# A change to a kernel

A Trainium2 kernel in raw Bass for eight cores. Each change is traced through the code before it is run; then its result is given, and at the end why.

## The inputs

The reference program's inputs, by name, type and shape, before any split over the cores:

~~~text
L0_attn_x: float32 [8, 2048, 1024]
L0_attn_Wq: float32 [1024, 1024]
L0_attn_Wk: float32 [1024, 1024]
L0_attn_Wv: float32 [1024, 1024]
L0_attn_Wo: float32 [1024, 1024]
L0_ffn_W1: float32 [4096, 1024]
L0_ffn_b1: float32 [4096]
L0_ffn_W2: float32 [1024, 4096]
L0_ffn_b2: float32 [1024]
L1_attn_Wq: float32 [1024, 1024]
L1_attn_bq: float32 [1024]
L1_attn_Wk: float32 [1024, 1024]
L1_attn_bk: float32 [1024]
L1_attn_Wv: float32 [1024, 1024]
L1_attn_bv: float32 [1024]
L1_attn_Wo: float32 [1024, 1024]
L1_attn_bo: float32 [1024]
L1_attn_U: float32 [64, 32]
L1_attn_V: float32 [64, 32]
L1_ffn_router_w: float32 [8, 1024]
L1_ffn_w_gate: float32 [8, 1024, 4096]
L1_ffn_w_up: float32 [8, 1024, 4096]
L1_ffn_w_down: float32 [8, 4096, 1024]
~~~

## The kernel

This version passes the check below. Parts that the changes do not touch are left out, as marked.

~~~python
import contextlib
import numpy as np
import concourse.bass as bass
import concourse.mybir as mybir
from concourse.bass_utils import run_bass_kernel_spmd
from concourse.bass_core_rust import IndirectOffsetOnAxis
F32 = mybir.dt.float32
BF16 = mybir.dt.bfloat16
I32 = mybir.dt.int32
AF = mybir.ActivationFunctionType
ALU = mybir.AluOpType
AX = mybir.AxisListType
N_CORES = 8
D, T, H, HD, R, FF, NE = 1024, 2048, 16, 64, 32, 4096, 8
DC, KC, FC = D // 128, T // 128, FF // 128
TH = T // 2
LN_EPS = 1e-5
NZERO = 16
class Prog:
    def __init__(self, nc, stack):
        self.nc, self.stack = nc, stack
        sb = lambda name, shape, dt: stack.enter_context(nc.sbuf_tensor(name, shape, dt))
        self.psum = stack.enter_context(nc.psum_tensor("ps", [128, 4096], F32))
        self.ident = sb("ident", [128, 128], F32)
        self.identb = sb("identb", [128, 128], BF16)
        self.ones_row = sb("ones_row", [1, 512], BF16)
# ... lines 27 to 30 left out
        self.ustrictb = sb("ustrictb", [128, 128], BF16)
        self.eps = sb("eps", [128, 1], F32)
        self.onesb = sb("onesb", [128, 128], BF16)
# ... lines 34 to 40 left out
        self.casts, self.zeros = 0, 0
        self.zeroed, self.dispatched = one("xg_zeroed"), one("xg_dispatched")
        self.ring = [one(f"ring_landed{i}") for i in range(RING)]
# ... lines 44 to 47 left out
    def sbuf(self, name, shape, dt):
        self.nbuf += 1
        return self.nc.sbuf_tensor(f"{name}_{self.nbuf}", shape, dt)
# ... lines 51 to 57 left out
                def _(g):
                    for a, b in zip(cut, cut[1:]):
                        g.sem_clear(range(nums[a], nums[b - 1] + 1))
# ... lines 61 to 64 left out
    def bank(self, b, w=512, p=128, p0=0):
        return self.psum[p0:p0 + p, b * 512:b * 512 + w]
# ... lines 67 to 93 left out
def layernorm(k, x_tm, xln, weights=(), nb=8):
# ... lines 95 to 102 left out
        def _(q):
            for tc in range(KC):
                b = tc % nb
                if tc >= nb:
                    q.wait_ge(nm, tc - nb + 1)
                q.dma_start(out=xi[:, b * D:(b + 1) * D], in_=x_tm[tc * 128:(tc + 1) * 128, :]).then_inc(ld[b], 16)
        @block.gpsimd
        def _(g):
            for dst, src in weights:
                g.dma_start(out=dst.rearrange("p (c n) -> p c n", c=DC),
                            in_=src.rearrange("(c p) n -> p c n", p=128)).then_inc(k.cast_landed, 16)
                k.casts += 1
        @block.vector
        def _(v):
            def stats(tc):
                b = tc % nb
                v.wait_ge(ld[b], 16 * (tc // nb + 1))
                if tc >= nb:
                    v.wait_ge(ag, tc - nb + 1)
                v.bn_stats(stt[:, b * 12:b * 12 + 6], xi[:, b * D:b * D + 512])
                v.bn_stats(stt[:, b * 12 + 6:b * 12 + 12], xi[:, b * D + 512:b * D + 1024]).then_inc(st, 1)
            def aggregate(tc):
                b = tc % nb
                v.wait_ge(st, tc + 1)
                if tc >= nb:
                    v.wait_ge(nm, tc - nb + 1)
                v.bn_aggr(mv[:, 2 * b:2 * b + 2], stt[:, b * 12:b * 12 + 12]).then_inc(ag, 1)
            def inverse(tc):
                b = tc % nb
                v.wait_ge(sq, tc + 1)
                v.reciprocal(rstd[:, b:b + 1], mv[:, 2 * b + 1:2 * b + 2]).then_inc(rs, 1)
            def normalise(tc):
                b = tc % nb
                v.wait_ge(rs, tc + 1)
                if tc >= 2:
                    v.wait_ge(tr, tc - 1)
                v.tensor_scalar(xn[:, (tc % 2) * D:(tc % 2) * D + D], xi[:, b * D:(b + 1) * D], mv[:, 2 * b:2 * b + 1],
                                rstd[:, b:b + 1], ALU.subtract, ALU.mult).then_inc(nm, 1)
# ... lines 141 to 150 left out
        def _(pe):
            for tc in range(KC):
                pe.wait_ge(nm, tc + 1)
                if tc >= 2:
                    pe.wait_ge(ev, tc - 1)
                for dc in range(DC):
                    o = (tc % 2) * D + dc * 128
                    m = pe.transpose(k.bankb(6 + tc % 2, 1024)[:, dc * 128:dc * 128 + 128], xn[:, o:o + 128], k.identb[:, :])
                m.then_inc(tr, 1)
# ... lines 160 to 179 left out
    part = {m: m - m // 3 for m in range(n_all // 2) if m % 3 < 2}
    with k.sbuf("qkv_w", [128, 6 * 1024], F32) as w, k.sbuf("qkv_abs", [128, 1024], BF16) as ab, nc.Block() as block:
        @block.sync
        def _(s):
            for i in range(64):
                if i >= 6:
                    s.wait_ge((sumv, suma)[i % 2], i // 2 - 2)
                s.dma_start(out=w[:, i % 6 * 1024:i % 6 * 1024 + 1024],
                            in_=views[i // 32][:, i % 32 * 1024:i % 32 * 1024 + 1024]).then_inc(ld[i % 6], 16)
# ... lines 189 to 237 left out
def attention(k, q, kk, v, y, P, causal, scale, zero, weights=(), prefetch=None):
    nc = k.nc
    w = 128 // P
    sc, ex, msk, av, cp, rc, zr = k.sems("at_scores", "at_exp", "at_mask", "at_av", "at_copied", "at_recip", "at_zero")
    items = [(g, qi) for g in range(H // P) for qi in range(4)]
    groups, width, diag = [], [], []
    if causal:
        for i, (g, qi) in enumerate(items):
# ... lines 246 to 255 left out
        every = [(i, j, kc, 0) for i in range(len(items)) for kc in range(KC) for j in range(P)]
# ... lines 257 to 260 left out
    ng = len(groups)
    lag = 3 if causal else 2
    nr = lag + 2
    segs = [sorted({e[0] for e, o in gr}) for gr in groups]
    nseg = [sum(len(s) for s in segs[:n]) for n in range(ng + 1)]
    ndiag = [sum(diag[:n]) for n in range(ng + 1)]
    last = {i: n for n in range(ng) for i in segs[n]}
# ... lines 268 to 272 left out
        def _(s):
            s.wait_ge(zr, 1)
            rows = zero.rearrange("(p a) d -> p a d", p=128)
            n = rows.shape[1] // NZERO
            for i in range(NZERO):
                s.dma_start(out=rows[:, i * n:(i + 1) * n, :],
                            in_=zrow[:, :].unsqueeze(1).to_broadcast([128, n, D])).then_inc(k.zeroed, 16)
            k.zeros += NZERO
            s.wait_ge(k.zeroed, 16 * k.zeros)
        @block.gpsimd
        def _(g):
            g.memset(zrow[:, :], 0.0).then_inc(zr, 1)
            for dst, src in weights:
                g.dma_start(out=dst.rearrange("p (c n) -> p c n", c=DC),
                            in_=src.rearrange("(c p) n -> p c n", p=128)).then_inc(k.cast_landed, 16)
                k.casts += 1
            if prefetch is not None:
                prefetch(g)
# ... lines 291 to 327 left out
        def _(s):
            for n in range(ng):
                s.wait_ge(sc, n + 1)
                if n >= nr:
                    s.wait_ge(av, nseg[n - nr + 1])
                s.activation(p[:, (n % nr) * 1536:(n % nr) * 1536 + width[n]],
                             k.psum[:, (n % 2) * 1536:(n % 2) * 1536 + width[n]], AF.Exp, scale=scale).then_inc(ex, 1)
# ... lines 335 to 360 left out
def out_proj_residual(k, w, y, nd, x_in, x_out, bias=None):
    nc = k.nc
    ld0, ld1, ld2, ld3, st0, st1, st2, st3, mm, add = k.sems(
        "op_x0", "op_x1", "op_x2", "op_x3", "op_st0", "op_st1", "op_st2", "op_st3", "op_mm", "op_add")
    ld, st = (ld0, ld1, ld2, ld3), (st0, st1, st2, st3)
# ... lines 366 to 398 left out
        def _(v):
            for tc in range(KC):
                v.wait_ge(mm, tc + 1)
                v.wait_ge(ld[tc % 4], 16 * (tc // 4 + 1))
                xt = xi[:, (tc % 4) * D:(tc % 4) * D + D]
                v.tensor_add(xt, k.psum[:, (tc % 2) * 1024:(tc % 2) * 1024 + 1024], xt).then_inc(add, 1)
def l0_attention(k, x_in, x_out, W, xg, w1, w2):
    with contextlib.ExitStack() as es:
        sb = lambda name, n: es.enter_context(k.sbuf(name, [128, n], BF16))
        xln, q, kk, v = sb("a_xln", DC * T), sb("a_q", DC * T), sb("a_k", DC * T), sb("a_v", KC * D)
# ... lines 409 to 415 left out
def l0_ffn(k, x_in, x_out, W):
    nc = k.nc
    in0, in1, in2, in3, rs0, rs1, st0, st1, sca, scm, sts, agg, sqr, rsd, low, til, tr, ev, lb, mm, ge, ym, ad = k.sems(
        "f_in0", "f_in1", "f_in2", "f_in3", "f_res0", "f_res1", "f_st0", "f_st1", "f_scale", "f_scale_mm", "f_stats", "f_aggr", "f_sqrt", "f_rstd", "f_low", "f_tile", "f_tr", "f_evac",
        "f_b1", "f_mm", "f_gelu", "f_ymm", "f_add")
    ind, rsl, sto = (in0, in1, in2, in3), (rs0, rs1), (st0, st1)
    k.casts += 1
    items = [("x", 0, t) for t in range(4)] + [("w", i, 0) for i in range(64)] + [("x", c, t) for c in (1, 2, 3) for t in range(4)]
    x_item = {it[1:]: i for i, it in enumerate(items) if it[0] == "x"}
    with contextlib.ExitStack() as es:
        sb = lambda name, shape, dt: es.enter_context(k.sbuf(name, shape, dt))
        w1t, w2t = sb("f_w1t", [128, DC * FF], BF16), sb("f_w2t", [128, FC * D], BF16)
        h, xln = sb("f_h", [128, FC * 512], BF16), sb("f_xln", [128, 2 * DC * 512], BF16)
# ... lines 429 to 431 left out
        stt, mv, rstd = sb("f_stt", [128, 4 * 12], F32), sb("f_mv", [128, 8], F32), sb("f_rstd", [128, 4], F32)
        tot, row = sb("f_tot", [128, 2], F32), sb("f_row", [1, 4], F32)
        block = es.enter_context(nc.Block())
        w1v, w2v = w1t.rearrange("p (c n) -> p c n", c=DC), w2t.rearrange("p (c n) -> p c n", c=FC)
        xv = xln.rearrange("p (b c t) -> p b c t", b=2, c=DC)
        var = mv.rearrange("p (t s) -> p t s", s=2)[:, :, 1]
# ... lines 438 to 445 left out
        def place(i):
            kind, a, t = items[i]
            if kind == "x":
                return xv[:, a % 2, :, t * 128:t * 128 + 128]
            if a < 32:
                return w1v[:, :, a * 128:(a + 1) * 128]
            r, c = divmod(a - 32, 4)
            return w2v[:, c * 8:c * 8 + 8, r * 128:(r + 1) * 128]
# ... lines 454 to 491 left out
        def _(g):
            g.dma_start(out=b2[0:1, :], in_=W["b2"].rearrange("(a d) -> a d", a=1)).then_inc(k.cast_landed, 16)
# ... lines 494 to 543 left out
            def normalise(c, t):
                i = x_item[c, t]
                if i >= 2:
                    v.wait_ge(tr, i - 1)
                v.tensor_scalar(made(i), staged(i), mv[:, 2 * t:2 * t + 1], rstd[:, t:t + 1], ALU.subtract, ALU.mult).then_inc(til, 1)
# ... lines 549 to 635 left out
        def _(s):
            def roots(c):
# ... lines 638 to 656 left out
def fold_low_rank(k, W, wqz, wkz, wvz, woz, bqk, bvz, bo, spare):
    nc = k.nc
    lw, lo, lv, lb = k.fold_landed
    mm, ev, tr, tcp, bm, be = k.sems("fo_mm", "fo_read", "fo_tr", "fo_tr_read", "fo_b_mm", "fo_b_read")
    with contextlib.ExitStack() as es:
        sb = lambda name, n, p=128: es.enter_context(k.sbuf(name, [p, n], BF16))
# ... lines 663 to 665 left out
        block = es.enter_context(nc.Block())
# ... lines 667 to 680 left out
        def _(pe):
# ... lines 682 to 703 left out
            for n in range(16):
                hg, half = divmod(n, 4)[0], n % 2
# ... lines 706 to 722 left out
        def _(s):
            for i in range(DC):
                s.wait_ge(tr, i + 1)
                s.activation(wot[:, i * D:(i + 1) * D], k.bankb(6 + i % 2, 1024), AF.Copy).then_inc(tcp, 1)
        @block.vector
        def _(vec):
# ... lines 729 to 734 left out
            for n in range(16):
                hg, half = divmod(n, 4)[0], n % 2
# ... lines 737 to 746 left out
def low_rank_projections(k, xln, wqz, wkz, wvz, bqk, bvz, zq, zk, zv):
    nc = k.nc
    mm, eva, evv = k.sems("lp_mm", "lp_read_act", "lp_read_dve")
    n_fm = 32
    with nc.Block() as block:
# ... lines 752 to 771 left out
        def target(n):
            if n >= n_fm:
                return zv[:, (n - n_fm) * 512:(n - n_fm) * 512 + 512]
            which, r = divmod(n, 16)
            return (zq, zk)[which][:, r * 512:r * 512 + 512]
        @block.scalar
        def _(s):
            for n in range(1, n_fm + KC, 2):
                s.wait_ge(mm, n + 1)
                if n < n_fm:
                    which, oc = n // 16, (n % 16) // 4
                    s.activation(target(n), k.bank(n % 4), AF.Identity, bias=bqk[:, which * 4 + oc:which * 4 + oc + 1]).then_inc(eva, 1)
                else:
                    s.activation(target(n), k.bank(n % 4), AF.Copy).then_inc(eva, 1)
        @block.vector
        def _(vec):
            for n in range(0, n_fm + KC, 2):
                vec.wait_ge(mm, n + 1)
                if n < n_fm:
                    which, oc = n // 16, (n % 16) // 4
# ... lines 792 to 1009 stand in the diff
    k.nbuf += 1
    label = lambda part, v="": f"tiles{k.nbuf}_{part}{v}"
    def choose(lo, hi):
        if lo == hi:
            eng.br(label("first", lo))
# ... lines 1015 to 1018 left out
        choose(mid + 1, hi)
        nc.enter_bb(label("upto", f"{lo}_{mid}"))
        choose(lo, mid)
    choose(0, CT)
# ... lines 1023 to 1035 left out
def load_slot(k, g, W, ring, s):
# ... lines 1037 to 1043 left out
    g.dma_start(out=weight_slot(ring, s).rearrange("p (c n) -> p c n", c=8), in_=src).then_inc(k.ring[s % RING], 16)
# ... lines 1045 to 1049 left out
def experts(k, W, xg, ye, ntile, ring):
    nc = k.nc
    names = ("x_landed0", "x_landed1", "x_tr", "x_evac", "gu", "silu", "h", "down0", "down1", "y0", "y1", "y0_st", "y1_st")
    hs = k.sems(*[f"ex_{n}_{e}" for n in names for e in range(NE)], "ex_slots_read", "ex_x_done", "ex_y_done", "ex_y_stored")
    xl0, xl1, xtr, xev, gum, sil, hdn, dm0, dm1, yv0, yv1, ys0, ys1 = [hs[i * NE:(i + 1) * NE] for i in range(len(names))]
    rel, xall, yall, yfin = hs[len(names) * NE:]
    xl, dm, yv, ys, wl = (xl0, xl1), (dm0, dm1), (yv0, yv1), (ys0, ys1), k.ring
    with contextlib.ExitStack() as es:
        sb = lambda name, shape, dt: es.enter_context(k.sbuf(name, shape, dt))
# ... lines 1059 to 1064 left out
        block = es.enter_context(nc.Block())
        def group_tiles(g):
            return range(4 * g, min(4 * g + 4, CT))
        tiles = {}
        def counts(name, eng):
            tiles[name] = [eng.value_load(ntile[0:1, e:e + 1]) for e in range(NE + 1)]
            return tiles[name]
# ... lines 1072 to 1079 stand in the diff
            nt = counts("sync", q)
            def load(e, g):
                n = len(group_tiles(g))
                r = e * T + g * 512
                q.dma_start(out=xs[:, 0:n * D].rearrange("p (a n) -> p a n", a=n),
                            in_=xg[r:r + n * 128, :].rearrange("(a p) n -> p a n", p=128)).then_inc(xl[g % 2][e], 16)
# ... lines 1086 to 1092 left out
            for e in range(NE):
# ... lines 1094 to 1099 left out
                for dh in range(2):
                    def store(t):
# ... lines 1102 to 1104 left out
                        q.dma_start(out=ye[r:r + 128, dh * 512:dh * 512 + 512], in_=y[:, o:o + 512]).then_inc(ys[dh][e], 16)
# ... lines 1106 to 1113 left out
        def _(pe):
# ... lines 1115 to 1167 left out
            def down(e, dh):
                s0 = SLOTS * e + GU_SLOTS + 4 * dh
# ... lines 1170 to 1199 left out
        def _(s):
# ... lines 1201 to 1206 left out
            def gates(e):
                def part(vn, fcs):
# ... lines 1209 to 1261 left out
    rel, xl, xtr, xev, gum, sil, hdn, dm, yv, ys = [hs[i * NE:(i + 1) * NE] for i in range(len(names))]
# ... lines 1263 to 1265 left out
        sb = lambda name, shape, dt: es.enter_context(k.sbuf(name, shape, dt))
# ... lines 1267 to 1272 left out
        block = es.enter_context(nc.Block())
# ... lines 1274 to 1383 left out
def combine(k, x_in, out_tm, ye, pidx, cwt):
    nc = k.nc
    names = ("x", "sum", "st")
    hs = k.sems(*[f"co_{n}{b}" for n in names for b in range(4)])
    ldx, ad, st = hs[0:4], hs[4:8], hs[8:12]
    with k.sbuf("co_x", [128, 4 * D], F32) as xi, k.sbuf("co_y", [128, 4 * 2 * D], BF16) as yb, nc.Block() as block:
        @block.sync
        def _(q):
            def load(tc):
                b = tc % 4
                if tc >= 4:
                    q.wait_ge(st[b], 16 * (tc // 4))
                q.dma_start(out=xi[:, b * D:b * D + D], in_=x_in[tc * 128:(tc + 1) * 128, :]).then_inc(ldx[b], 16)
            for tc in range(3):
                load(tc)
            for tc in range(KC):
                b = tc % 4
                q.wait_ge(ad[b], 2 * (tc // 4 + 1))
                q.dma_start(out=out_tm[tc * 128:(tc + 1) * 128, :], in_=xi[:, b * D:b * D + D]).then_inc(st[b], 16)
# ... lines 1403 to 1407 left out
        def _(g):
            rows = g.to_reg(NE * T - 1)
            for tc in range(KC):
# ... lines 1411 to 1413 left out
                for c in range(2):
                    g.indirect_dma_start(yb[:, (2 * b + c) * D:(2 * b + c + 1) * D], None, ye[:, :],
                                         IndirectOffsetOnAxis(pidx[:, c * KC + tc:c * KC + tc + 1], 0),
                                         bounds_check=rows, oob_is_err=False).then_inc(k.gathered[b], 16)
        @block.vector
        def _(v):
            for tc in range(KC):
                b = tc % 4
                xt = xi[:, b * D:b * D + D]
                v.wait_ge(ldx[b], 16 * (tc // 4 + 1))
                v.wait_ge(k.gathered[b], 32 * (tc // 4 + 1))
                v.scalar_tensor_tensor(xt, yb[:, 2 * b * D:2 * b * D + D], cwt[:, tc:tc + 1], xt, ALU.mult, ALU.add).then_inc(ad[b], 1)
                v.wait_ge(ad[b], 2 * (tc // 4) + 1)
                v.scalar_tensor_tensor(xt, yb[:, (2 * b + 1) * D:(2 * b + 2) * D], cwt[:, KC + tc:KC + tc + 1], xt,
                                       ALU.mult, ALU.add).then_inc(ad[b], 1)
def layer1(k, x_in, x_mid, out_tm, Wa, Wf, xg, ye):
    with k.sbuf("m_pidx", [128, 2 * KC], I32) as pidx, k.sbuf("m_cw", [128, 2 * KC], F32) as cwt, \
# ... lines 1431 to 1440 stand in the diff
WSHAPES = {
    "L0_attn_Wq": (D, D), "L0_attn_Wk": (D, D), "L0_attn_Wv": (D, D), "L0_attn_Wo": (D, D),
    "L0_ffn_W1": (FF, D), "L0_ffn_b1": (FF,), "L0_ffn_W2": (D, FF), "L0_ffn_b2": (D,),
    "L1_attn_Wq": (D, D), "L1_attn_bq": (D,), "L1_attn_Wk": (D, D), "L1_attn_bk": (D,),
    "L1_attn_Wv": (D, D), "L1_attn_bv": (D,), "L1_attn_Wo": (D, D), "L1_attn_bo": (D,),
    "L1_attn_U": (HD, R), "L1_attn_V": (HD, R),
# ... lines 1447 to 1449 left out
def build_program():
    nc = bass.Bass("TRN2", target_bir_lowering=False)
    stack = contextlib.ExitStack()
    k = Prog(nc, stack)
    wd = {n: nc.dram_tensor(n, list(s), F32, kind="ExternalInput").ap() for n, s in WSHAPES.items()}
    part = lambda prefix: {n[len(prefix):]: a for n, a in wd.items() if n.startswith(prefix)}
    x0 = nc.dram_tensor("x0", [T, D], F32, kind="ExternalInput").ap()
    out = nc.dram_tensor("out", [T, D], F32, kind="ExternalOutput").ap()
    tokens = lambda name: nc.dram_tensor(name, [T, D], F32, kind="Internal").ap()
    x1, x2, x3 = tokens("x1"), tokens("x2"), tokens("x3")
    xg = nc.dram_tensor("xg", [NE * T, D], BF16, kind="Internal").ap()
    ye = nc.dram_tensor("ye", [NE * T, D], BF16, kind="Internal").ap()
# ... lines 1462 to 1474 left out
~~~

## The check

Each version is built for the chip and then run in the instruction-level simulator with its race detector on. The run must end, and the outputs must be finite and agree with the reference within bounds. A version can fail by a data race, a semaphore race, a deadlock, NaN or inf, wrong values, a read of memory that it has not written, or a refusal by the build. The simulator fills memory that was never written with NaN and refuses most reads of bytes that still belong to an earlier tile.

## Change 1, to the kernel above

~~~diff
--- before.py
+++ after.py
@@ -792,218 +792,352 @@
                     vec.tensor_scalar(target(n), k.bank(n % 4), bqk[:, which * 4 + oc:which * 4 + oc + 1], None, ALU.add).then_inc(evv, 1)
                 else:
                     vec.tensor_copy(target(n), k.bank(n % 4)).then_inc(evv, 1)
-def l1_attention(k, x_in, x_out, W, ye, ring, prefetch):
-    with contextlib.ExitStack() as es:
-        sb = lambda name, n, p=128, dt=BF16: es.enter_context(k.sbuf(name, [p, n], dt))
-        y, zq, zk, zv = sb("b_y", 4 * T), sb("b_zq", 4 * T), sb("b_zk", 4 * T), sb("b_zv", KC * 512)
-        woz, bo = sb("b_woz", 4 * D), sb("b_bo", D, 1)
-        bqk, bvz = sb("b_bqk", 8, 128, F32), sb("b_bvz", 512, 1)
-        wqz, wkz, wvz = [ring[:, i * DC * 512:(i + 1) * DC * 512] for i in range(3)]
-        xln = ring[:, 3 * DC * 512:3 * DC * 512 + DC * T]
-        fold_low_rank(k, W, wqz, wkz, wvz, woz, bqk, bvz, bo, ring[:, 3 * DC * 512:])
-        layernorm(k, x_in, xln, nb=6)
-        low_rank_projections(k, xln, wqz, wkz, wvz, bqk, bvz, zq, zk, zv)
-        attention(k, zq, zk, zv, y, 4, False, float(R) ** -0.5, ye, prefetch=prefetch)
-        out_proj_residual(k, woz, y, 4, x_in, x_out, bias=bo)
-def route(k, x_in, W, xg, pidx, cwt, ntile):
+def attention_and_routing(k, zq, zk, zv, woz, bo, x_in, x_mid, router_w, ring, prefetch, ye, xg, pidx, cwt, ntile):
     nc = k.nc
-    ld0, ld1, ld2, ld3, lw, st, ag, sq, rs, nm, xb, tr, ev, lg, ch, exd, cst, mkd, rkd, pid = k.sems(
-        "ro_x0", "ro_x1", "ro_x2", "ro_x3", "ro_w", "ro_stats", "ro_aggr", "ro_sqrt", "ro_rstd", "ro_norm", "ro_bf16", "ro_tr",
-        "ro_evac", "ro_logits", "ro_chain", "ro_exp", "ro_const", "ro_mask", "ro_rank", "ro_index")
-    ld = (ld0, ld1, ld2, ld3)
+    ld0, ld1, ld2, ld3, st0, st1, st2, st3, lw, sc, ex, av, cp, rc, zr, pst, rel, sts, agg, sqr, rsd, xbs, nrm, ch, exd, mkd, \
+        pid, cst = k.sems(
+            "ar_x0", "ar_x1", "ar_x2", "ar_x3", "ar_st0", "ar_st1", "ar_st2", "ar_st3", "ar_router", "ar_scores", "ar_exp",
+            "ar_av", "ar_copied", "ar_y", "ar_zero", "ar_step", "ar_step_read", "ar_stats", "ar_aggr", "ar_sqrt", "ar_rstd",
+            "ar_xbf16", "ar_norm", "ar_chain", "ar_softmax_exp", "ar_mask", "ar_index", "ar_const")
+    ld, st = (ld0, ld1, ld2, ld3), (st0, st1, st2, st3)
+    P, w, lag, nr, scale = 4, 32, 2, 4, float(R) ** -0.5
+    items = [(g, qi) for qi in range(4) for g in range(4)]
+    every = [(i, j, kc) for i in range(16) for kc in range(KC) for j in range(P)]
+    groups, width = [], []
+    for a in range(0, len(every), 5):
+        for part in (every[a:a + 3], every[a + 3:a + 5]):
+            if part:
+                groups.append([(e, b * 512) for b, e in enumerate(part)])
+                width.append(512 * len(part))
+    ng = len(groups)
+    start = lambda n: n % 2 * 1536
+    segs = [sorted({x[0][0] for x in gr}) for gr in groups]
+    nseg = [sum(len(x) for x in segs[:n]) for n in range(ng + 1)]
+    last = {i: n for n in range(ng) for i in segs[n]}
+    end = ng + lag
+    steps = [("project", t, hf) for t in range(4) for hf in range(2)] + [
+        ("turn", 0, 0), ("turn", 0, 1), ("turn", 1, 0), ("logits", 0, 0), ("turn", 1, 1), ("turn", 2, 0), ("logits", 1, 0),
+        ("turn", 2, 1), ("turn", 3, 0), ("logits", 2, 0), ("turn", 3, 1), ("logits", 3, 0), ("ranks", 0, 0)]
+    S, K = len(steps), 23
+    at = {x: u for u, x in enumerate(steps)}
+    when = {}
+    def plan(n, *what):
+        when.setdefault(n, []).append(what)
+    for c in range(4):
+        done = [last[min(4 * c + 3 + a, 15)] + lag for a in range(3)]
+        n = lambda a, d: done[a] + d if c < 3 else end
+        for u in range(8):
+            plan(n(0, 4 + 2 * u), "step", c, u)
+        plan(n(0, 22), "roots", c)
+        plan(n(1, 1), "normalise", c)
+        for u in range(8, S - 1):
+            plan(n(1, 3 + 15 * (u - 8) // 8), "step", c, u)
+        plan(n(2, 2), "logits_max", c)
+        plan(n(2, 5), "logits_exp", c)
+        plan(n(2, 6), "choose", c)
+        plan(n(2, 14), "step", c, S - 1)
+    def place(c, u):
+        return 7 if c < 3 else (7, 0, 1, 2)[u % 4]
     with contextlib.ExitStack() as es:
         sb = lambda name, shape, dt: es.enter_context(k.sbuf(name, shape, dt))
-        xi, xn = sb("ro_xi", [128, 4 * D], F32), sb("ro_xn", [128, 2 * D], F32)
-        xnb = sb("ro_xnb", [128, KC * D], BF16)
-        xt = sb("ro_xt", [128, 2 * D], F32)
-        stt, mv, rstd = sb("ro_st", [128, 4 * 12], F32), sb("ro_mv", [128, 8], F32), sb("ro_rs", [128, 4], F32)
-        rwt = sb("ro_rwt", [128, DC * NE], F32)
-        ci, cf = sb("ro_ci", [128, 2 * NE], I32), sb("ro_cf", [128, 2 * NE], F32)
-        big = lambda name: sb(name, [128, KC * NE], F32).rearrange("p (t e) -> p t e", e=NE)
-        col = lambda name: sb(name, [128, KC], F32)
-        s0, s1, s2, sel1, sel2 = big("ro_s0"), big("ro_s1"), big("ro_s2"), big("ro_sel1"), big("ro_sel2")
-        c0, m1, m2, i0, rd, pf = col("ro_c0"), col("ro_m1"), col("ro_m2"), col("ro_i0"), col("ro_rd"), col("ro_pf")
-        mk = sb("ro_mk", [128, KC * NE], BF16)
-        cnt = sb("ro_cnt", [128, NE], I32)
+        p, y = sb("ar_p", [128, nr * 1536], BF16), sb("ar_y", [128, 2 * 4 * 512], BF16)
+        raw, inv, zrow = sb("ar_raw", [128, 1024], F32), sb("ar_inv", [128, 512], F32), sb("ar_zrow", [128, D], BF16)
+        stt, mv, rstd = sb("ar_stt", [128, 4 * 12], F32), sb("ar_mv", [128, 8], F32), sb("ar_rstd", [128, 4], F32)
+        rwt = sb("ar_rwt", [128, DC * NE], F32)
+        ci, cf, base = sb("ar_ci", [128, 2 * NE], I32), sb("ar_cf", [128, 2 * NE], F32), sb("ar_base", [128, NE], F32)
+        big = lambda name, dt=F32: sb(name, [128, 4 * NE], dt).rearrange("p (t e) -> p t e", e=NE)
+        col = lambda name: sb(name, [128, 4], F32)
+        lgt, s0, s1, s2, sel1, sel2 = big("ar_lg"), big("ar_s0"), big("ar_s1"), big("ar_s2"), big("ar_sel1"), big("ar_sel2")
+        mk = sb("ar_mk", [128, 4 * NE], BF16)
+        c0, m1, m2, i0, rd, pf = col("ar_c0"), col("ar_m1"), col("ar_m2"), col("ar_i0"), col("ar_rd"), col("ar_pf")
+        cnt = sb("ar_cnt", [128, NE], I32)
         block = es.enter_context(nc.Block())
-        wide = lambda c: c[:, :].unsqueeze(2).to_broadcast([128, KC, NE])
-        each = lambda c: c.unsqueeze(1).to_broadcast([128, KC, NE])
-        logits = k.bank(4, KC * NE).rearrange("p (t e) -> p t e", e=NE)
-        rank = k.bank(5, KC * NE).rearrange("p (t e) -> p t e", e=NE)
+        spare = ring.bitcast(F32)[:, 8 * SLOT // 2:12 * SLOT // 2]
+        x = [spare[:, t * D:(t + 1) * D] for t in range(4)]
+        xt = [spare[:, 4 * D + b * D:4 * D + (b + 1) * D] for b in range(2)]
+        xnb = [ring[:, 11 * SLOT + t * D:11 * SLOT + (t + 1) * D] for t in range(4)]
+        var = mv.rearrange("p (t s) -> p t s", s=2)[:, :, 1]
+        wide = lambda a: a[:, :].unsqueeze(2).to_broadcast([128, 4, NE])
+        each = lambda a: a.unsqueeze(1).to_broadcast([128, 4, NE])
+        row = lambda c, t: slice((4 * c + t) * 128, (4 * c + t) * 128 + 128)
         @block.sync
         def _(q):
             with nc.allow_non_contiguous_dma("router weights by feature"):
                 for dc in range(DC):
                     q.dma_start(out=rwt[:, dc * NE:dc * NE + NE],
-                                in_=W["router_w"][:, dc * 128:dc * 128 + 128].rearrange("e p -> p e")).then_inc(lw, 16)
-            for tc in range(KC):
-                b = tc % 4
-                if tc >= 4:
-                    q.wait_ge(nm, tc - 3)
-                q.dma_start(out=xi[:, b * D:(b + 1) * D], in_=x_in[tc * 128:(tc + 1) * 128, :]).then_inc(ld[b], 16)
+                                in_=router_w[:, dc * 128:dc * 128 + 128].rearrange("e p -> p e")).then_inc(lw, 16)
+            for t in range(4):
+                q.dma_start(out=x[t], in_=x_in[row(0, t), :]).then_inc(ld[t], 16)
+            q.wait_ge(zr, 1)
+            rows = ye.rearrange("(p a) d -> p a d", p=128)
+            n = rows.shape[1] // NZERO
+            for i in range(NZERO):
+                q.dma_start(out=rows[:, i * n:(i + 1) * n, :],
+                            in_=zrow[:, :].unsqueeze(1).to_broadcast([128, n, D])).then_inc(k.zeroed, 16)
+            k.zeros += NZERO
+            for c in range(4):
+                for t in range(4):
+                    q.wait_ge(rel, S * c + 2 * t + 2)
+                    q.dma_start(out=x_mid[row(c, t), :], in_=x[t]).then_inc(st[t], 16)
+                if c < 3:
+                    for t in range(4):
+                        q.wait_ge(pst, S * c + at["turn", t, 1] + 1)
+                        q.dma_start(out=x[t], in_=x_in[row(c + 1, t), :]).then_inc(ld[t], 16)
+            for t in range(4):
+                q.wait_ge(st[t], 16 * 4)
+            q.wait_ge(k.zeroed, 16 * k.zeros)
         @block.gpsimd
         def _(g):
+            g.memset(zrow[:, :], 0.0).then_inc(zr, 1)
             g.iota(ci[:, 0:NE], pattern=[[-1, NE]], base=NE, channel_multiplier=0)
             g.iota(ci[:, NE:2 * NE], pattern=[[T, NE]], base=0, channel_multiplier=0).then_inc(cst, 1)
-            rows = g.to_reg(NE * T - 1)
-            g.wait_ge(pid, 2)
-            g.wait_ge(xb, KC)
-            for tc in range(KC):
-                for c in range(2):
-                    g.indirect_dma_start(xg[:, :], IndirectOffsetOnAxis(pidx[:, c * KC + tc:c * KC + tc + 1], 0),
-                                         xnb[:, tc * D:(tc + 1) * D], None,
-                                         bounds_check=rows, oob_is_err=False).then_inc(k.dispatched, 16)
+            prefetch(g)
+            limit = g.to_reg(NE * T - 1)
+            for c in range(4):
+                g.wait_ge(xbs, 4 * (c + 1))
+                g.wait_ge(pid, 2 * (c + 1))
+                for tc in range(4 * c, 4 * c + 4):
+                    for b in range(2):
+                        g.indirect_dma_start(xg[:, :], IndirectOffsetOnAxis(pidx[:, b * KC + tc:b * KC + tc + 1], 0),
+                                             xnb[tc % 4], None, bounds_check=limit, oob_is_err=False).then_inc(k.dispatched, 16)
             g.wait_ge(k.dispatched, 16 * 2 * KC)
+        @block.tensor
+        def _(pe):
+            def scores(n):
+                if n >= 2:
+                    pe.wait_ge(ex, n - 1)
+                for (i, j, kc), o in groups[n]:
+                    g, qi = items[i]
+                    m = pe.matmul(k.psum[:, start(n) + o:start(n) + o + 512],
+                                  zk[j * w:j * w + w, g * T + kc * 128:g * T + kc * 128 + 128],
+                                  zq[j * w:j * w + w, g * T + qi * 512:g * T + qi * 512 + 512])
+                m.then_inc(sc, 1)
+            def values(n):
+                pe.wait_ge(ex, n + 1)
+                for i in segs[n]:
+                    part = [a for a in groups[n] if a[0][0] == i]
+                    g, qi = items[i]
+                    if i >= 1 and part[0][0][1:] == (0, 0):
+                        pe.wait_ge(cp, 2 * i)
+                    for bank, ones in ((5, False), (6, True)):
+                        for (i_, j, kc), o in part:
+                            lhs = k.onesb[:, 0:w] if ones else zv[:, kc * 512 + (g * P + j) * w:kc * 512 + (g * P + j) * w + w]
+                            m = pe.matmul(k.bank(bank)[j * w:j * w + w, :], lhs,
+                                          p[:, (n % nr) * 1536 + o:(n % nr) * 1536 + o + 512],
+                                          start=kc == 0, stop=kc == KC - 1)
+                    m.then_inc(av, 1)
+            def step(c, u):
+                kind, t, hf = steps[u]
+                a = S * c + u
+                bank = place(c, u)
+                if c < 3:
+                    if a >= 1:
+                        pe.wait_ge(rel, a)
+                else:
+                    pe.wait_ge(rel, a - 3 if u >= 3 else S * c)
+                    if u == 0:
+                        pe.wait_ge(ex, ng)
+                if kind == "project":
+                    if u == 0:
+                        pe.wait_ge(rc, 2 * (4 * c + 4))
+                    for g in range(4):
+                        o = (c % 2) * 2048 + g * 512 + t * 128
+                        pe.matmul(k.bank(bank), y[:, o:o + 128], woz[:, g * D + hf * 512:g * D + hf * 512 + 512],
+                                  start=g == 0, stop=False)
+                    m = pe.matmul(k.bank(bank), k.ones_row[0:1, 0:128], bo[0:1, hf * 512:hf * 512 + 512], start=False, stop=True)
+                elif kind == "turn":
+                    pe.wait_ge(nrm, 4 * c + t + 1)
+                    for j in range(4):
+                        m = pe.transpose(k.bank(bank)[:, j * 128:j * 128 + 128],
+                                         x[t][:, hf * 512 + j * 128:hf * 512 + j * 128 + 128], k.ident[:, :])
+                elif kind == "logits":
+                    pe.wait_ge(rel, S * c + at["turn", t, 1] + 1)
+                    if t == 0 and c == 0:
+                        pe.wait_ge(lw, 16 * DC)
+                    for dc in range(DC):
+                        m = pe.matmul(k.bank(bank, NE), xt[t % 2][:, dc * 128:dc * 128 + 128], rwt[:, dc * NE:dc * NE + NE],
+                                      start=dc == 0, stop=dc == DC - 1)
+                else:
+                    pe.wait_ge(mkd, c + 1)
+                    pe.matmul(k.bank(bank, 4 * NE), k.ustrictb[:, :], mk[:, :], start=True, stop=False)
+                    for b in range(3):
+                        pe.matmul(k.bank(bank, 4 * NE)[:, (b + 1) * NE:4 * NE].rearrange("p (t e) -> p t e", e=NE), k.onesb[:, :],
+                                  mk[:, b * NE:b * NE + NE].unsqueeze(1).to_broadcast([128, 3 - b, NE]), start=False, stop=b == 2)
+                    for b in range(4):
+                        m = pe.matmul(k.bank(bank, 5 * NE)[:, 4 * NE:5 * NE], k.onesb[:, :], mk[:, b * NE:b * NE + NE],
+                                      start=b == 0, stop=b == 3)
+                m.then_inc(pst, 1)
+            for n in range(end + 1):
+                if n < ng:
+                    scores(n)
+                if lag <= n < end:
+                    values(n - lag)
+                for kind, *arg in when.get(n, ()):
+                    if kind == "step":
+                        step(*arg)
+        @block.scalar
+        def _(s):
+            for n in range(end + 1):
+                for kind, *arg in when.get(n, ()):
+                    if kind == "roots":
+                        s.wait_ge(agg, 4 * (arg[0] + 1))
+                        s.activation(var, var, AF.Sqrt, bias=k.eps[:, :]).then_inc(sqr, 1)
+                    elif kind == "logits_exp":
+                        s.wait_ge(ch, K * arg[0] + 2)
+                        s.activation(s1, s0, AF.Exp).then_inc(exd, 1)
+                if n < ng:
+                    s.wait_ge(sc, n + 1)
+                    if n >= nr:
+                        s.wait_ge(av, nseg[n - nr + 1])
+                    s.activation(p[:, (n % nr) * 1536:(n % nr) * 1536 + width[n]],
+                                 k.psum[:, start(n):start(n) + width[n]], AF.Exp, scale=scale).then_inc(ex, 1)
         @block.vector
         def _(v):
-            def stats(tc):
-                b = tc % 4
-                v.wait_ge(ld[b], 16 * (tc // 4 + 1))
-                if tc >= 4:
-                    v.wait_ge(ag, tc - 3)
-                v.bn_stats(stt[:, b * 12:b * 12 + 6], xi[:, b * D:b * D + 512])
-                v.bn_stats(stt[:, b * 12 + 6:b * 12 + 12], xi[:, b * D + 512:b * D + 1024]).then_inc(st, 1)
-            def aggregate(tc):
-                b = tc % 4
-                v.wait_ge(st, tc + 1)
-                if tc >= 4:
-                    v.wait_ge(nm, tc - 3)
-                v.bn_aggr(mv[:, 2 * b:2 * b + 2], stt[:, b * 12:b * 12 + 12]).then_inc(ag, 1)
-            def inverse(tc):
-                b = tc % 4
-                v.wait_ge(sq, tc + 1)
-                v.reciprocal(rstd[:, b:b + 1], mv[:, 2 * b + 1:2 * b + 2]).then_inc(rs, 1)
-            def normalise(tc):
-                b = tc % 4
-                v.wait_ge(rs, tc + 1)
-                if tc >= 2:
-                    v.wait_ge(tr, tc - 1)
-                    v.wait_ge(xb, tc - 1)
-                v.tensor_scalar(xn[:, (tc % 2) * D:(tc % 2) * D + D], xi[:, b * D:(b + 1) * D], mv[:, 2 * b:2 * b + 1],
-                                rstd[:, b:b + 1], ALU.subtract, ALU.mult).then_inc(nm, 1)
-            for i in range(KC + 3):
-                if i < KC:
-                    stats(i)
-                if 1 <= i <= KC:
-                    aggregate(i - 1)
-                if 2 <= i <= KC + 1:
-                    inverse(i - 2)
-                if i >= 3:
-                    normalise(i - 3)
+            def finish(i, done):
+                g, qi = items[i]
+                v.wait_ge(av, done)
+                if i >= 1:
+                    v.wait_ge(rc, 2 * i)
+                v.tensor_copy(raw[:, 0:512], k.bank(5)).then_inc(cp, 1)
+                v.tensor_copy(raw[:, 512:1024], k.bank(6)).then_inc(cp, 1)
+                v.wait_ge(cp, 2 * i + 2)
+                v.reciprocal(inv[:, :], raw[:, 512:1024]).then_inc(rc, 1)
+                v.wait_ge(rc, 2 * i + 1)
+                o = (qi % 2) * 2048 + g * 512
+                v.tensor_mul(y[:, o:o + 512], raw[:, 0:512], inv[:, :]).then_inc(rc, 1)
+            def take(c, u):
+                kind, t, hf = steps[u]
+                a = S * c + u
+                bank = place(c, u)
+                v.wait_ge(pst, a + 1)
+                if kind == "project":
+                    half = x[t][:, hf * 512:hf * 512 + 512]
+                    v.wait_ge(ld[t], 16 * (c + 1))
+                    v.tensor_add(half, k.bank(bank), half).then_inc(rel, 1)
+                    v.wait_ge(rel, a + 1)
+                    stats = v.bn_stats(stt[:, t * 12 + hf * 6:t * 12 + hf * 6 + 6], half)
+                    if hf:
+                        stats.then_inc(sts, 1)
+                        v.wait_ge(sts, 4 * c + t + 1)
+                        v.bn_aggr(mv[:, 2 * t:2 * t + 2], stt[:, t * 12:t * 12 + 12]).then_inc(agg, 1)
+                elif kind == "turn":
+                    v.tensor_copy(xt[t % 2][:, hf * 512:hf * 512 + 512], k.bank(bank)).then_inc(rel, 1)
+                elif kind == "logits":
+                    v.tensor_copy(lgt[:, t, :], k.bank(bank, NE)).then_inc(rel, 1)
+                else:
+                    rows_of(c, k.bank(bank, 4 * NE).rearrange("p (t e) -> p t e", e=NE), k.bank(bank, 5 * NE)[:, 4 * NE:5 * NE])
+            def normalise(c):
+                v.wait_ge(sqr, c + 1)
+                v.reciprocal(rstd[:, :], var).then_inc(rsd, 1)
+                v.wait_ge(rsd, c + 1)
+                if c >= 1:
+                    v.wait_ge(k.dispatched, 16 * 8 * c)
+                for t in range(4):
+                    v.wait_ge(st[t], 16 * (c + 1))
+                    v.tensor_scalar(xnb[t], x[t], mv[:, 2 * t:2 * t + 1], rstd[:, t:t + 1], ALU.subtract, ALU.mult).then_inc(xbs, 1)
+                    v.tensor_scalar(x[t], x[t], mv[:, 2 * t:2 * t + 1], rstd[:, t:t + 1], ALU.subtract, ALU.mult).then_inc(nrm, 1)
+            def logits_max(c):
+                v.wait_ge(rel, S * c + S - 1)
+                v.reduce_max(c0[:, :], lgt, axis=AX.X).then_inc(ch, 1)
+                v.wait_ge(ch, K * c + 1)
+                v.tensor_sub(s0, lgt, wide(c0)).then_inc(ch, 1)
+            def choose(c):
+                b = K * c
+                v.wait_ge(exd, c + 1)
+                v.reduce_sum(c0[:, :], s1, axis=AX.X).then_inc(ch, 1)
+                v.wait_ge(ch, b + 3)
+                v.reciprocal(rd[:, :], c0[:, :]).then_inc(ch, 1)
+                v.wait_ge(ch, b + 4)
+                v.tensor_mul(s0, s1, wide(rd)).then_inc(ch, 1)
+                v.wait_ge(ch, b + 5)
+                v.reduce_max(m1[:, :], s0, axis=AX.X).then_inc(ch, 1)
+                v.wait_ge(ch, b + 6)
+                v.tensor_tensor(s1, s0, wide(m1), ALU.is_equal).then_inc(ch, 1)
+                v.wait_ge(ch, b + 7)
+                v.tensor_mul(s1, s1, each(cf[:, 0:NE])).then_inc(ch, 1)
+                v.wait_ge(ch, b + 8)
+                v.reduce_max(i0[:, :], s1, axis=AX.X).then_inc(ch, 1)
+                v.wait_ge(ch, b + 9)
+                v.tensor_tensor(sel1, s1, wide(i0), ALU.is_equal).then_inc(ch, 1)
+                v.wait_ge(ch, b + 10)
+                v.scalar_tensor_tensor(s2, sel1, -4.0, s0, ALU.mult, ALU.add).then_inc(ch, 1)
+                v.wait_ge(ch, b + 11)
+                v.reduce_max(m2[:, :], s2, axis=AX.X).then_inc(ch, 1)
+                v.wait_ge(ch, b + 12)
+                v.tensor_tensor(s1, s2, wide(m2), ALU.is_equal).then_inc(ch, 1)
+                v.wait_ge(ch, b + 13)
+                v.tensor_mul(s1, s1, each(cf[:, 0:NE])).then_inc(ch, 1)
+                v.wait_ge(ch, b + 14)
+                v.reduce_max(i0[:, :], s1, axis=AX.X).then_inc(ch, 1)
+                v.wait_ge(ch, b + 15)
+                v.tensor_tensor(sel2, s1, wide(i0), ALU.is_equal).then_inc(ch, 1)
+                v.wait_ge(ch, b + 16)
+                v.tensor_add(mk.rearrange("p (t e) -> p t e", e=NE), sel1, sel2).then_inc(mkd, 1)
+                v.tensor_add(rd[:, :], m1[:, :], m2[:, :]).then_inc(ch, 1)
+                v.wait_ge(ch, b + 17)
+                v.reciprocal(c0[:, :], rd[:, :]).then_inc(ch, 1)
+                v.wait_ge(ch, b + 18)
+                v.tensor_mul(cwt[:, 4 * c:4 * c + 4], m1[:, :], c0[:, :])
+                v.tensor_mul(cwt[:, KC + 4 * c:KC + 4 * c + 4], m2[:, :], c0[:, :])
+            def rows_of(c, rank, count):
+                b = K * c
+                v.tensor_add(s0, rank, each(base[:, :])).then_inc(ch, 1)
+                v.wait_ge(ch, b + 19)
+                v.tensor_add(base[:, :], count, base[:, :]).then_inc(rel, 1)
+                v.tensor_mul(s1, s0, sel1).then_inc(ch, 1)
+                v.tensor_mul(s2, s0, sel2).then_inc(ch, 1)
+                v.wait_ge(ch, b + 20)
+                v.reduce_sum(pf[:, :], s1, axis=AX.X).then_inc(ch, 1)
+                v.wait_ge(ch, b + 21)
+                v.reduce_sum(i0[:, :], s2, axis=AX.X).then_inc(ch, 1)
+                v.wait_ge(ch, b + 22)
+                v.tensor_copy(pidx[:, 4 * c:4 * c + 4], pf[:, :]).then_inc(pid, 1)
+                v.wait_ge(ch, b + 23)
+                v.tensor_copy(pidx[:, KC + 4 * c:KC + 4 * c + 4], i0[:, :]).then_inc(pid, 1)
             v.wait_ge(cst, 1)
-            v.tensor_copy(cf[:, :], ci[:, :]).then_inc(ch, 1)
-            v.wait_ge(lg, KC)
-            v.reduce_max(c0[:, :], logits, axis=AX.X).then_inc(ch, 1)
-            v.wait_ge(ch, 2)
-            v.tensor_sub(s0, logits, wide(c0)).then_inc(ch, 1)
-            v.wait_ge(exd, 1)
-            v.reduce_sum(c0[:, :], s1, axis=AX.X).then_inc(ch, 1)
-            v.wait_ge(ch, 4)
-            v.reciprocal(rd[:, :], c0[:, :]).then_inc(ch, 1)
-            v.wait_ge(ch, 5)
-            v.tensor_mul(s0, s1, wide(rd)).then_inc(ch, 1)
-            v.wait_ge(ch, 6)
-            v.reduce_max(m1[:, :], s0, axis=AX.X).then_inc(ch, 1)
-            v.wait_ge(ch, 7)
-            v.tensor_tensor(s1, s0, wide(m1), ALU.is_equal).then_inc(ch, 1)
-            v.wait_ge(ch, 8)
-            v.tensor_mul(s1, s1, each(cf[:, 0:NE])).then_inc(ch, 1)
-            v.wait_ge(ch, 9)
-            v.reduce_max(i0[:, :], s1, axis=AX.X).then_inc(ch, 1)
-            v.wait_ge(ch, 10)
-            v.tensor_tensor(sel1, s1, wide(i0), ALU.is_equal).then_inc(ch, 1)
-            v.wait_ge(ch, 11)
-            v.scalar_tensor_tensor(s2, sel1, -4.0, s0, ALU.mult, ALU.add).then_inc(ch, 1)
-            v.wait_ge(ch, 12)
-            v.reduce_max(m2[:, :], s2, axis=AX.X).then_inc(ch, 1)
-            v.wait_ge(ch, 13)
-            v.tensor_tensor(s1, s2, wide(m2), ALU.is_equal).then_inc(ch, 1)
-            v.wait_ge(ch, 14)
-            v.tensor_mul(s1, s1, each(cf[:, 0:NE])).then_inc(ch, 1)
-            v.wait_ge(ch, 15)
-            v.reduce_max(i0[:, :], s1, axis=AX.X).then_inc(ch, 1)
-            v.wait_ge(ch, 16)
-            v.tensor_tensor(sel2, s1, wide(i0), ALU.is_equal).then_inc(ch, 1)
-            v.wait_ge(ch, 17)
-            v.tensor_add(mk.rearrange("p (t e) -> p t e", e=NE), sel1, sel2).then_inc(mkd, 1)
-            v.tensor_add(rd[:, :], m1[:, :], m2[:, :]).then_inc(ch, 1)
-            v.wait_ge(ch, 18)
-            v.reciprocal(c0[:, :], rd[:, :]).then_inc(ch, 1)
-            v.wait_ge(ch, 19)
-            v.tensor_mul(cwt[:, 0:KC], m1[:, :], c0[:, :])
-            v.tensor_mul(cwt[:, KC:2 * KC], m2[:, :], c0[:, :])
-            v.wait_ge(rkd, 1)
-            v.tensor_add(s0, rank, each(cf[:, NE:2 * NE])).then_inc(ch, 1)
-            v.tensor_scalar_add(cnt[:, :], k.bank(6, NE), 127.0).then_inc(ch, 1)
-            v.wait_ge(ch, 21)
-            v.tensor_single_scalar(ntile[:, 0:NE], cnt[:, :], 7, ALU.arith_shift_right).then_inc(ch, 1)
-            v.tensor_mul(s1, s0, sel1).then_inc(ch, 1)
-            v.tensor_mul(s2, s0, sel2).then_inc(ch, 1)
-            v.wait_ge(ch, 23)
-            v.reduce_sum(pf[:, :], s1, axis=AX.X).then_inc(ch, 1)
-            v.wait_ge(ch, 24)
-            v.reduce_sum(i0[:, :], s2, axis=AX.X).then_inc(ch, 1)
+            v.tensor_copy(cf[:, :], ci[:, :])
+            v.tensor_copy(base[:, :], ci[:, NE:2 * NE]).then_inc(cst, 1)
+            v.wait_ge(cst, 2)
+            for n in range(end + 1):
+                if lag <= n < end:
+                    for a, i in enumerate(segs[n - lag]):
+                        if last[i] == n - lag:
+                            finish(i, nseg[n - lag] + a + 1)
+                for kind, *arg in when.get(n, ()):
+                    if kind == "step":
+                        take(*arg)
+                    elif kind == "normalise":
+                        normalise(*arg)
+                    elif kind == "logits_max":
+                        logits_max(*arg)
+                    elif kind == "choose":
+                        choose(*arg)
+            v.wait_ge(rel, S * 4)
+            v.tensor_sub(base[:, :], base[:, :], cf[:, NE:2 * NE]).then_inc(cst, 1)
+            v.wait_ge(cst, 3)
+            v.tensor_scalar_add(cnt[:, :], base[:, :], 127.0).then_inc(cst, 1)
+            v.wait_ge(cst, 4)
+            v.tensor_single_scalar(ntile[:, 0:NE], cnt[:, :], 7, ALU.arith_shift_right).then_inc(cst, 1)
+            v.wait_ge(cst, 5)
             v.reduce_max(ntile[:, NE:NE + 1], ntile[:, 0:NE], axis=AX.X)
-            v.wait_ge(ch, 25)
-            v.tensor_copy(pidx[:, 0:KC], pf[:, :]).then_inc(pid, 1)
-            v.wait_ge(ch, 26)
-            v.tensor_copy(pidx[:, KC:2 * KC], i0[:, :]).then_inc(pid, 1)
-        @block.tensor
-        def _(pe):
-            pe.wait_ge(lw, 16 * DC)
-            for tc in range(KC + 1):
-                if tc < KC:
-                    b = tc % 2
-                    pe.wait_ge(nm, tc + 1)
-                    if tc >= 2:
-                        pe.wait_ge(ev, tc - 1)
-                    for dc in range(DC):
-                        m = pe.transpose(k.psum[:, b * 1024 + dc * 128:b * 1024 + dc * 128 + 128],
-                                         xn[:, b * D + dc * 128:b * D + dc * 128 + 128], k.ident[:, :])
-                    m.then_inc(tr, 1)
-                if tc >= 1:
-                    t0 = tc - 1
-                    b = t0 % 2
-                    pe.wait_ge(ev, t0 + 1)
-                    for dc in range(DC):
-                        m = pe.matmul(k.bank(4, KC * NE)[:, t0 * NE:t0 * NE + NE],
-                                      xt[:, b * D + dc * 128:b * D + dc * 128 + 128],
-                                      rwt[:, dc * NE:dc * NE + NE], start=dc == 0, stop=dc == DC - 1)
-                    m.then_inc(lg, 1)
-            pe.wait_ge(mkd, 1)
-            pe.matmul(k.bank(5, KC * NE), k.ustrictb[:, :], mk[:, :], start=True, stop=False)
-            for tc in range(KC - 1):
-                pe.matmul(k.bank(5, KC * NE)[:, (tc + 1) * NE:KC * NE].rearrange("p (t e) -> p t e", e=NE), k.onesb[:, :],
-                          mk[:, tc * NE:tc * NE + NE].unsqueeze(1).to_broadcast([128, KC - 1 - tc, NE]),
-                          start=False, stop=tc == KC - 2)
-            for tc in range(KC):
-                m = pe.matmul(k.bank(6, NE), k.onesb[:, :], mk[:, tc * NE:tc * NE + NE], start=tc == 0, stop=tc == KC - 1)
-            m.then_inc(rkd, 1)
-        @block.scalar
-        def _(s):
-            def copies(tc):
-                b = tc % 2
-                s.wait_ge(nm, tc + 1)
-                s.activation(xnb[:, tc * D:(tc + 1) * D], xn[:, b * D:b * D + D], AF.Copy).then_inc(xb, 1)
-                s.wait_ge(tr, tc + 1)
-                if tc >= 2:
-                    s.wait_ge(lg, tc - 1)
-                s.activation(xt[:, b * D:b * D + D], k.psum[:, b * 1024:b * 1024 + 1024], AF.Copy).then_inc(ev, 1)
-            for tc in range(KC + 2):
-                if tc < KC:
-                    b = tc % 4
-                    s.wait_ge(ag, tc + 1)
-                    s.activation(mv[:, 2 * b + 1:2 * b + 2], mv[:, 2 * b + 1:2 * b + 2], AF.Sqrt, bias=k.eps[:, :]).then_inc(sq, 1)
-                if tc >= 2:
-                    copies(tc - 2)
-            s.wait_ge(ch, 3)
-            s.activation(s1, s0, AF.Exp).then_inc(exd, 1)
+def l1_attention(k, x_in, x_mid, Wa, Wf, ye, ring, prefetch, xg, pidx, cwt, ntile):
+    with contextlib.ExitStack() as es:
+        sb = lambda name, n, p=128, dt=BF16: es.enter_context(k.sbuf(name, [p, n], dt))
+        zq, zk, zv = sb("b_zq", 4 * T), sb("b_zk", 4 * T), sb("b_zv", KC * 512)
+        woz, bo = sb("b_woz", 4 * D), sb("b_bo", D, 1)
+        bqk, bvz = sb("b_bqk", 8, 128, F32), sb("b_bvz", 512, 1)
+        wqz, wkz, wvz = [ring[:, i * DC * 512:(i + 1) * DC * 512] for i in range(3)]
+        xln = ring[:, 3 * DC * 512:3 * DC * 512 + DC * T]
+        fold_low_rank(k, Wa, wqz, wkz, wvz, woz, bqk, bvz, bo, ring[:, 3 * DC * 512:])
+        layernorm(k, x_in, xln, nb=6)
+        low_rank_projections(k, xln, wqz, wkz, wvz, bqk, bvz, zq, zk, zv)
+        attention_and_routing(k, zq, zk, zv, woz, bo, x_in, x_mid, Wf["router_w"], ring, prefetch, ye, xg, pidx, cwt, ntile)
 CT = 9
 CAP = CT * 128
 GU_BLOCKS = {0: (), 1: ((0, 128),), 2: ((0, 256),), 3: ((0, 384),), 4: ((0, 512),),
              5: ((0, 384), (384, 256)), 6: ((0, 384), (384, 384)), 7: ((0, 512), (512, 384)), 8: ((0, 512), (512, 512)),
              9: ((0, 384), (384, 384), (768, 384))}
-RING, SLOT = 12, 4096
+RING, SLOT, AHEAD = 12, 4096, 8
 GU_SLOTS, SLOTS = 16, 24
 def by_tiles(k, eng, nt, first, rest):
     nc = k.nc
@@ -1072,8 +1206,9 @@
         @block.gpsimd
         def _(g):
             counts("gpsimd", g)
-            for s in range(RING, SLOTS * NE):
-                g.wait_ge(rel, s - RING + 1)
+            for s in range(AHEAD, SLOTS * NE):
+                if s >= RING:
+                    g.wait_ge(rel, s - RING + 1)
                 load_slot(k, g, W, ring, s)
         @block.sync
         def _(q):
@@ -1431,10 +1566,9 @@
             k.sbuf("m_nt", [128, NE + 1], I32) as ntile:
         with k.sbuf("m_ring", [128, RING * SLOT], BF16) as ring:
             def prefetch(g):
-                for s in range(RING):
+                for s in range(AHEAD):
                     load_slot(k, g, Wf, ring, s)
-            l1_attention(k, x_in, x_mid, Wa, ye, ring, prefetch)
-            route(k, x_mid, Wf, xg, pidx, cwt, ntile)
+            l1_attention(k, x_in, x_mid, Wa, Wf, ye, ring, prefetch, xg, pidx, cwt, ntile)
             tiles = experts(k, Wf, xg, ye, ntile, ring)
         overflow(k, Wf, xg, ye, ntile, tiles)
         combine(k, x_mid, out_tm, ye, pidx, cwt)
~~~

### Trace

**Step 1. Inventory, in diff order.**
- `l1_attention` and `route` become `attention_and_routing`: 28 semaphores, items ordered by `qi`, and a `when` table of 21 routing steps per 512-token chunk.
- PSUM: scores at `n % 2 * 1536`, values in banks 5 and 6, steps in bank 7 (for `c == 3` in 7, 0, 1, 2).
- SBUF: `x`, `xt` and `xnb` are views of ring slots 8 to 11. `y` holds two chunks. `base` carries expert counts across chunks.
- Sync does loads, `ye` zeroing and `x_mid` stores. Gpsimd prefetches, then dispatches per chunk.
- `AHEAD = 8`: the prefetch covers slots 0..7, and experts starts at 8, waiting on `rel` only from 12.
- `layer1` drops the `route` call.

**Step 2. Score groups and banks.** `every` has 16·16·4 = 1024 entries. Fives split 3+2, and a=1020 gives 3+1, so ng=410. Even groups take banks 0-2 and odd ones 3-4. Does an odd group reach bank 5? Its width is at most 1024 columns from 1536, so it ends at 2560, where bank 5 begins. Bank reuse: `pe.wait_ge(ex, n - 1)` covers group n-2.

**Step 3. Values and evacuation.** `values(n)` waits for `ex` n+1. The `p` slot n%4 is rewritten after `av >= nseg[n-3]`, which covers groups up to n-4. Item 1 begins at entry 64, inside group 25 (entries 63, 64). There PE increments `av` for item 0's segment, then waits for `cp` 2. Vector's `finish(0)` waits for `nseg[25] + 1`, which PE has already given, so there is no cycle. Each head accumulates in its own 32-partition quadrant; the Trainium skill's PSUM page scopes `first_mm` to bank × quadrant, so `start=kc == 0` for j=1 leaves j=0 intact. `raw` reuse is held by `rc` 2i.

**Step 4. Plan order.** An item is 25.6 groups. For c<3: projections at done0+4..+18, roots +22, normalise done1+1, steps 8..19 at done1+3..+23, logits_max done2+2, exp +5, choose +6, ranks +14. The done values lie 25 or 26 apart, so every line keeps its order, and the next chunk starts about 102 groups after done0. For c=3 everything is at `end`=412 in insertion order, and `range(end + 1)` reaches it.

**Step 5. Can the engines block each other?** Roots on scalar wait for `agg`, fed by steps PE issued by done0+18, needing no later exp. `choose` waits for `exd`; scalar reaches it after exps up to done2+4, which need values only through group done2+1, none of them behind `choose`. Normalise needs `st` (stores gated by `rel` 21c+2t+2) and, from c=1, dispatches of the earlier chunk, whose `pid` came from `rows_of(c-1)`. At c=3 the chain is projections, `agg`, roots, normalise, turns, logits, exp, choose, ranks, each waiting backward. No cycle appears.

**Step 6. Bank 7 and the tail banks.** For c<3, `rel >= a` means every former step was read. For c=3, u=4 reuses bank 7 with `rel >= a-3`, which is u=0 read; u<3 waits for 63. Are banks 0-2 still being read by an exp? `pe.wait_ge(ex, ng)` at u=0 closes that. Steps 20 and 16 share bank 7, and `rel` a-3 covers step 16.

**Step 7. x buffers.** Project u=2t, 2t+1 add into `x[t]` after `ld[t]` 16(c+1). The store waits for both. Normalise overwrites in place only after `st[t]` 16(c+1). The next load waits for `pst` 21c+`at["turn", t, 1]`+1, hence for both transposes; the bf16 read precedes `nrm`, which PE waited for. Each `ld[t]` and `st[t]` has one DMA in flight, so no partial sum can satisfy a wait.

**Step 8. xt and y.** `xt[0]` is rewritten by turn (2,0), u=13, after logits 0, u=11; vector's `pst` wait implies that matmul finished. `xt[1]` has 16 against 14. Logits waits for the copy of turn (t,1). `y` half c%2 is rewritten at chunk c+2, after vector waited on chunk c's projections; PE starts reading at `rc` 2(4c+4).

**Step 9. xnb and dispatch.** `normalise(c)` waits for `dispatched` 128c. At that moment exactly 8c DMAs have been issued, because gpsimd needs `xbs` 4(c+1) for the next. The sum is therefore the full one. Two `pid` increments per chunk match `2 * (c + 1)`, and the last wait is 512.

**Step 10. The `ch` chain.** logits_max gives 1, 2. choose gives 3 (sum), 4, 5, 6, 7, 8, 9, 10 (sel1), 11, 12, 13, 14, 15, 16 (sel2), 17, 18. `rows_of` gives 19, s1 20, s2 21, pf 22, i0 23. That matches K=23. The sum into `pf` waits for 20 and that into `i0` for 21; the copies wait for 22 and 23. Scalar writes `s1` after `ch` 23c+2, past earlier readers.

**Step 11. Rank and base.** The rank matmuls fill columns 0:32, then the count group starts at 32:40 in the same bank. Its start clears bits across the bank; is rank lost? Only bits are cleared, not data, and the rank group is complete with no later accumulation. `s0` is computed from the old `base`, and `ch` 19 precedes the update. The next read of `base` comes after a wait for `rel` 21(c+1)+20. After `rel` 84, `base` minus the offsets is the token count, and +127, >>7 gives `ntile` as before. `cst` runs 1 to 5.

**Step 12. Ring.** Bitcast view: fp32 16384..24575, used to 16384+6144=22528, which is bf16 45056 = 11·4096. `xnb` begins right there and fills slot 11. Prefetch touches 0..7. Experts loads 8..11 without `rel`; could a dispatch still read slot 11? `g.wait_ge(k.dispatched, 16 * 2 * KC)` and the block end close it. `bitcast` on the handle is not shown elsewhere in the printed lines; nothing printed rejects it.

**Step 13. Space.** Ring 98304, `b_` buffers 60448, `ar_` about 30.3 KB: about 189 KB plus small constants, against about 213 KB usable. The dropped `b_y` frees 16 KB during layernorm.

**Step 14. Removed waits and zeroing.** `ye` zeroing keeps `zr` before and `k.zeroed` at the end. `x_mid` is read only by combine, after `st[t]` 64. `rwt` is guarded by `lw` 128 before the first logits. `cf` and `base` are ready at `cst` 2.

**Step 15. Weighing.** No fault follows from the printed lines. The riskiest new access is the reuse of `xnb` and `x` inside the ring across chunks, closed by `v.wait_ge(k.dispatched, 16 * 8 * c)`, `v.wait_ge(st[t], 16 * (c + 1))` and sync's `pst` wait. The forecast is a pass; what remains open is the elided helpers and the builder's view of `bitcast`.

Verdict before the run: it passes the check (chance of passing: 86 in 100).

### Result

The version passed the check. It also gave the right result on a Trainium2 chip.

## Why change 1 passed

A near version failed with a data race:

~~~text
PsumBankConflict: PSUM bank conflict (core 0): Activation READ(ps) and the earlier PE WRITE(ps) both use PSUM bank 2, partitions 0-31, and nothing orders them: the earlier instruction is PE instruction #6830 and engine Activation is only synchronized with PE instructions through #6829.
Prior Instruction I-12393 :  PE Matmult out=[dt.float32@ps_set+1280:[[4096, 128], [1, 256]]] in=[dt.bfloat16@b_zq_45_set+524544:[[8192, 32], [1, 256]], dt.bfloat16@b_zk_46_set+524288:[[8192, 32], [1, 128]]] start_tensor_calc=True stop_tensor_calc=True tile_size=(32, 128) tile_position=(64, 0) 
[cut]
~~~

From that version to this one (the hunks that bear on the fault; 2 others are left out):

~~~diff
--- before.py
+++ after.py
@@ -806,9 +806,10 @@
     groups, width = [], []
     for a in range(0, len(every), 5):
-        five = every[a:a + 5]
-        groups.append([(five[0], 0, 512, 0), (five[1], 0, 512, 512), (five[2], 0, 256, 1024)])
-        groups.append([(five[2], 256, 256, 0)] + [(e, 0, 512, 256 + 512 * b) for b, e in enumerate(five[3:])])
-        width += [1280, 256 + 512 * len(five[3:])]
+        for part in (every[a:a + 3], every[a + 3:a + 5]):
+            if part:
+                groups.append([(e, b * 512) for b, e in enumerate(part)])
+                width.append(512 * len(part))
     ng = len(groups)
+    start = lambda n: n % 2 * 1536
     segs = [sorted({x[0][0] for x in gr}) for gr in groups]
     nseg = [sum(len(x) for x in segs[:n]) for n in range(ng + 1)]
@@ -906,9 +907,9 @@
                 if n >= 2:
                     pe.wait_ge(ex, n - 1)
-                for (i, j, kc), q0, wd, o in groups[n]:
+                for (i, j, kc), o in groups[n]:
                     g, qi = items[i]
-                    m = pe.matmul(k.psum[:, (n % 2) * 1280 + o:(n % 2) * 1280 + o + wd],
+                    m = pe.matmul(k.psum[:, start(n) + o:start(n) + o + 512],
                                   zk[j * w:j * w + w, g * T + kc * 128:g * T + kc * 128 + 128],
-                                  zq[j * w:j * w + w, g * T + qi * 512 + q0:g * T + qi * 512 + q0 + wd])
+                                  zq[j * w:j * w + w, g * T + qi * 512:g * T + qi * 512 + 512])
                 m.then_inc(sc, 1)
             def values(n):
@@ -989,6 +990,6 @@
                     if n >= nr:
                         s.wait_ge(av, nseg[n - nr + 1])
-                    s.activation(p[:, (n % nr) * 1280:(n % nr) * 1280 + width[n]],
-                                 k.psum[:, (n % 2) * 1280:(n % 2) * 1280 + width[n]], AF.Exp, scale=scale).then_inc(ex, 1)
+                    s.activation(p[:, (n % nr) * 1536:(n % nr) * 1536 + width[n]],
+                                 k.psum[:, start(n):start(n) + width[n]], AF.Exp, scale=scale).then_inc(ex, 1)
         @block.vector
         def _(v):
~~~

The easiest place to break was PSUM bank ownership between PE's scores and Activation's exp. `pe.wait_ge(ex, n - 1)` orders only groups of the same parity: PE may write group n while Activation still reads group n-1. That is sound only if neighbouring groups share no bank.

`start = lambda n: n % 2 * 1536` gives even groups columns 0 to 1535 (banks 0-2). Odd groups, at most 1024 wide, take 1536 to 2559 (banks 3-4), below the value banks 5 and 6.

The near version started at `(n % 2) * 1280`. An even group ended at column 1279 and an odd one began at 1280, both inside bank 2 (1024 to 1535). The message shows it: PE #6830 writes `ps_set+1280`, 256 columns, tile position (64, 0). This fits the odd group's first matmul, `(five[2], 256, 256, 0)`. Activation had waited only through #6829. Its own instruction is not named; likely it is the even group's exp. The columns were disjoint, so the conflict is one of bank, not of bytes.

The Trainium skill's PSUM page states the deciding rule: two engines must not access one bank × quadrant together, reads included, even at disjoint columns. The message applies it for bank 2, partitions 0-31.

The trace in hindsight. The forecast was right. Step 2 decided it: banks 0-2 against 3-4, an odd group ending at 2560, and reuse held by `ex`. It did not spell out that groups n and n-1 overlap in time, which is why the bank split is needed. Recounted and agreeing: 1024 entries, 410 groups, `end` 412, 21 steps, `ch` up to 23, `cst` up to 5, 128 per chunk on `dispatched`, 45056 as the start of slot 11, and 189040 bytes for ring, `b_` and `ar_` buffers. Steps 12 and 15 left `bitcast` and the elided helpers open; the passing build and run settle them for this version. Step 13 left the constants' size uncounted.

To carry over. When a double-buffered PSUM region is resized or moved, convert both halves' first and last columns to banks of 512 fp32: if one engine fills one half while another reads the other, no bank × quadrant may hold both, even at disjoint columns.
